# A change to a kernel

A Trainium2 kernel in raw Bass. Each change is traced through the code before it is run; then its result is given, and at the end why.

## The inputs

From the reference program:

~~~python
kernel_name = 'mk_decoder_postln_d2_seqx_r8_53abc7'
~~~

The reference program's inputs, by name, type and shape:

~~~text
x: float32 [32, 64, 256]
ctx_2048: float32 [32, 64, 256]
L0_attn_Wq: float32 [256, 256]
L0_attn_Wk: float32 [256, 256]
L0_attn_Wv: float32 [256, 256]
L0_attn_Wo: float32 [256, 256]
L0_attn_gamma: float32 [16]
L0_attn_beta: float32 [16]
L0_xattn_q_w: float32 [256, 256]
L0_xattn_q_b: float32 [256]
L0_xattn_k_w: float32 [256, 256]
L0_xattn_k_b: float32 [256]
L0_xattn_v_w: float32 [256, 256]
L0_xattn_v_b: float32 [256]
L0_xattn_k_img_w: float32 [256, 256]
L0_xattn_k_img_b: float32 [256]
L0_xattn_v_img_w: float32 [256, 256]
L0_xattn_v_img_b: float32 [256]
L0_xattn_o_w: float32 [256, 256]
L0_xattn_o_b: float32 [256]
L0_xattn_norm_q_w: float32 [256]
L0_xattn_norm_k_w: float32 [256]
L0_xattn_norm_k_img_w: float32 [256]
L0_ffn_Wg: float32 [16, 256]
L0_ffn_W1: float32 [16, 176, 256]
L0_ffn_W3: float32 [16, 176, 256]
L0_ffn_W2: float32 [16, 256, 176]
L0_ffn_Ws1: float32 [352, 256]
L0_ffn_Ws3: float32 [352, 256]
L0_ffn_Ws2: float32 [256, 352]
L1_attn_Wq: float32 [256, 256]
L1_attn_Wk: float32 [256, 64]
L1_attn_Wv: float32 [256, 64]
L1_attn_Wo: float32 [256, 256]
L1_xattn_Wq: float32 [256, 256]
L1_xattn_Wk: float32 [256, 256]
L1_xattn_Wv: float32 [256, 256]
L1_ffn_rw1: float32 [256, 128]
L1_ffn_rw2: float32 [128, 8]
L1_ffn_w1: float32 [8, 256, 1024]
L1_ffn_b1: float32 [8, 1024]
L1_ffn_w2: float32 [8, 1024, 256]
L1_ffn_b2: float32 [8, 256]
~~~

## The kernel

This version passes the check below. Parts that the changes do not touch are left out, as marked.

~~~python
import concourse.bass as bass
from concourse import mybir
from contextlib import ExitStack
import numpy as np
F32 = mybir.dt.float32
BF16 = mybir.dt.bfloat16
U32 = mybir.dt.uint32
ACT = mybir.ActivationFunctionType
ALU = mybir.AluOpType
AX = mybir.AxisListType.X
BATCH, SEQ, DIM = 32, 64, 256
TOKENS = BATCH * SEQ
P = 128
TILES = TOKENS // P
TG = 4
GROUPS = TILES // TG
GTOK = TG * P
KC = DIM // P
PER = P // SEQ
GSEQ = TG * PER
E0, I0, SHARED = 16, 176, 2
EALL = E0 + SHARED
# ... lines 23 to 28 left out
HS, SC = SHARED * I0, 3
class Steps:
    def __init__(self, sem, k=0):
        self.sem, self.k = sem, k
# ... lines 33 to 40 left out
def product(nc, dst, stills, movings):
    n = len(stills)
    for i in range(n):
        last = nc.tensor.matmul(dst, stills[i], movings[i], start=i == 0, stop=i == n - 1)
    return last
def chunks(x, t):
    return [x[:, m, t * P:(t + 1) * P] for m in range(KC)]
class Count:
    def __init__(self, es, nc, name, per=1, step=1, counted=None):
        self.per, self.step = per, step
        self.sem, self.base = (counted.sem, counted.base + counted.total) if counted else (
            es.enter_context(nc.semaphore(name)), 0)
        self.total = PAIRS * per * step
    def at(self, i, k=0):
        return self.base + (i * self.per + k + 1) * self.step
class Banks:
    def __init__(self, es, nc, name, banks, uses):
# ... lines 58 to 60 left out
        self.full = es.enter_context(nc.semaphore(name + "full"))
        self.emptied = {e: es.enter_context(nc.semaphore(name + "emptied" + e)) for e in "AD"}
        self.next = 0
    def bank(self, use):
        return self.banks[self.place[use] % len(self.banks)]
# ... lines 66 to 68 left out
    def before_fill(self, pe, use):
        i = self.place[use]
        assert i == self.next, (use, self.uses[self.next])
        self.next += 1
        if i >= len(self.banks):
            pe.wait_ge(*self.done(i - len(self.banks)))
    def wait_full(self, engine, use):
        engine.wait_ge(self.full, self.place[use] + 1)
    def wait_emptied(self, engine, use):
        engine.wait_ge(*self.done(self.place[use]))
def busy(nc, bank, block, n, blocks=4):
    dst = bank[:, 0:blocks * P].rearrange("p (c k) -> p c k", k=P)
    for _ in range(n):
        nc.tensor.matmul(dst, block, block.unsqueeze(1).broadcast_to([P, blocks, P]), start=True, stop=True)
PAIRS = TILES // 2
PTOK = 2 * P
RG = 4
# ... lines 86 to 98 left out
def layer0(nc, es, io, fx):
    PJ, SB, OB = fx.PJ, fx.SB, fx.OB
    X, XTA = fx.X, fx.XT
    ROUNDS = PAIRS + 2
    def inputs_of(g):
        return {name: [(name, g, i) for i in range(n)] for name, n in
                (("la_q", 2), ("la_k", 2), ("la_var", 1), ("la_v", 2), ("xa_k", 2), ("xa_ks", 1), ("xa_kb", 1),
                 ("xa_v", 2))}
    fill = {(i, s): [] for i in range(-1, ROUNDS) for s in range(4)}
    for g in range(GROUPS):
        n, i = inputs_of(g), 2 * (g - 1)
        if g == 0:
            fill[-1, 0] += n["la_q"] + n["la_k"] + n["la_var"] + n["la_v"]
            fill[0, 0] += n["xa_k"]
            fill[0, 1] += n["xa_ks"]
            fill[0, 2] += n["xa_kb"]
            fill[0, 3] += n["xa_v"]
        else:
            fill[i, 0] += n["la_q"]
            fill[i, 1] += n["la_k"]
            fill[i, 2] += n["la_var"]
            fill[i + 1, 0] += n["la_v"]
# ... lines 121 to 130 stand in the diff
               "xa_v": "D", "la_otr": "A", "la_out": "D", "xa_xtr": "A", "xa_q": "A", "xa_qs": "D", "xa_otr": "A",
               "xa_out": "D", "r_xtr": "A", "r_logit": "D"}
    def la(i):
        return i < PAIRS
    def xa(i):
        return 0 <= i - 1 < PAIRS
    def router(i):
        return 0 <= i - 2 < PAIRS
    uses = list(fill[-1, 0])
    for i in range(ROUNDS):
        uses += fill[i, 0]
        uses += [("r_xtr", i - 2)] * router(i)
        uses += fill[i, 1]
# ... lines 144 to 153 left out
    pj = Banks(es, nc, "l0_pj_", PJ, [(u, emptier[u[0]]) for u in uses])
    def sem(name):
        return es.enter_context(nc.semaphore("l0_" + name))
# ... lines 157 to 161 left out
    ls_full, xs_full, pt_full = count("ls_full"), count("xs_full"), count("pt_full", RG)
    ls_used, xs_used, pt_used = count("ls_used", RG), count("xs_used", RG), count("pt_used", RG)
    lw_ready, xw_ready = count("lw_ready", RG), count("xw_ready", RG)
    lo_full, lo_done, xo_full, xo_done = (count(n, 2) for n in ("lo_full", "lo_done", "xo_full", "xo_done"))
    fx.first_counts = {"pt_full": pt_full, "pt_used": pt_used, "lo_full": lo_full, "lo_done": lo_done,
                       "xo_full": xo_full, "xo_done": xo_done}
# ... lines 168 to 171 left out
    with ExitStack() as mem:
        def sb(name, shape):
            return mem.enter_context(nc.sbuf_tensor("l0_" + name, shape, F32))
        wqk, wv = sb("wqk", [P, KC, 2 * DIM]), sb("wv", [P, KC, DIM])
# ... lines 176 to 181 left out
        XTIN, CT = fx.inputs[:, 0], fx.inputs[:, 1]
        QM, KL = sb("QM", [P, 2, KC, GSEQ, 2, SEQ]), sb("KL", [P, 2, KC, GTOK])
        KX, V, V2 = (sb("KX", [P, 2, KC, GSEQ, 2, SEQ]), sb("V", [P, 2, TG, H16, 2 * 17]),
                     sb("V2", [P, 2, TG, PER, 8, 2 * 17]))
        SQ, SQK = sb("SQ", [P, 2 * KC, GTOK]), sb("SQK", [P, KC, GTOK])
        KR, RKB = sb("KR", [P, KC, GTOK]), sb("RKB", [P, GTOK])
        dq, tk, rk2 = sb("dq", [P, 2, TG, H16]), sb("tk", [P, TG, H16]), sb("rk2", [P, TG, H16])
        ks = sb("ks", [P, TG])
        W, WX, WT = sb("W", [P, RG, 4 * P]), sb("WX", [P, RG, 4 * P]), sb("WT", [P, RG, 4, P])
        O, OT, O2, OT2 = sb("O", [P, 2, DIM]), sb("OT", [P, KC, PTOK]), sb("O2", [P, 2, DIM]), sb("OT2", [P, KC, PTOK])
        XT = sb("XT", [P, KC, PTOK])
        SQQ, QX, qs = sb("SQQ", [P, KC, PTOK]), sb("QX", [P, KC, PTOK]), sb("qs", [P, 2, 2])
        mx, den = sb("mx", [P, RG, 8]), sb("den", [P, 2, H16])
# ... lines 195 to 200 stand in the diff
            @block.sync
            def _(sp):
                sp.dma_start(wnat[:, 0], io["la_wq"].rearrange("(m p) i -> p m i", p=P)).then_inc(ld_w, 16)
# ... lines 204 to 216 stand in the diff
                        "(t p) d -> p t d", p=P)).then_inc(ld_x.sem, 16)
                for i, n in enumerate(("qb", "kb", "nq", "nk")):
                    sp.dma_start(vecs[:, i], io[n]).then_inc(ld_n, 16)
                for dst, src in ((vb, io["vb"]), (ob, io["ob"])):
                    sp.dma_start(dst[:], src).then_inc(ld_n, 16)
                for dst, src in ((wv, io["la_wv"]), (wo, io["la_wo"]), (xwq, io["xa_wq"]), (xwk, io["xa_wk"]),
                                 (xwv, io["xa_wv"]), (xwo, io["xa_wo"]), (wg, io["wg"])):
                    sp.dma_start(dst[:], src.rearrange("(m p) o -> p m o", p=P)).then_inc(ld_n, 16)
                def zero(dst, done, n):
                    sp.dma_start(dst.rearrange("(n p) d -> p n d", p=P),
                                 fx.zeros[:].unsqueeze(1).broadcast_to([P, n, DIM])).then_inc(done, 16)
# ... lines 228 to 259 stand in the diff
            def _(pool):
                nc.gpsimd.memset(V[:], 0.0).then_inc(zeroed, 1)
                nc.gpsimd.memset(V2[:], 0.0).then_inc(zeroed, 1)
# ... lines 263 to 286 left out
                pool.wait_ge(fx.ready, fx.READY)
                pool.wait_ge(ld_n, NLOADS)
                pool.wait_ge(folded, 5)
                for i in range(ROUNDS):
                    if i == PAIRS - 2:
                        pj.wait_full(pool, ("xa_v", GROUPS - 1, 1))
                        nc.gpsimd.memset(fx.S13[:, :, :, HS:], 0.0)
                        nc.gpsimd.memset(fx.S2[:, SC - 1, :], 0.0).then_inc(fx.padded, 1)
                    if la(i):
                        norm_root(i, 0, ln1_stats, ln1_root)
                    for s in range(4):
                        for name, g, _ in fill[i, s]:
# ... lines 299 to 302 left out
                            elif name == "xa_kb":
# ... lines 304 to 312 left out
                    if xa(i):
                        norm_root(i - 1, 1, ln2_stats, ln2_root)
            @block.scalar
            def _(act):
# ... lines 317 to 332 stand in the diff
                            for a in range(2):
                                last = nc.scalar.activation(
                                    QM[:, g % 2, m, :, a, :], pj.bank(use)[:].rearrange("p (s q) -> p s q", s=GSEQ),
                                    ACT.Identity, bias=cbp[:, a:a + 1], scale=par[:, a:a + 1])
                            last.then_inc(pj.emptied["A"], 1)
                        elif name == "la_k":
                            pj.wait_full(act, use)
                            nc.scalar.activation(SQ[:, KC + m, :], pj.bank(use)[:], ACT.Square, bias=cbp[:, 2:3])
                            nc.scalar.activation(KL[:, g % 2, m, :], pj.bank(use)[:], ACT.Identity,
                                                 bias=cbp[:, 2:3]).then_inc(pj.emptied["A"], 1)
                        elif name == "xa_k":
                            pj.wait_full(act, use)
                            if g:
                                act.wait_ge(kx_full.sem, kx_full.at(g - 1))
                            nc.scalar.activation(SQK[:, m, :], pj.bank(use)[:], ACT.Square, bias=cols[:, 1, m:m + 1])
                            nc.scalar.activation(KR[:, m, :], pj.bank(use)[:], ACT.Identity,
                                                 bias=cols[:, 1, m:m + 1]).then_inc(pj.emptied["A"], 1)
                        elif name == "xa_kb":
                            pj.wait_full(act, use)
                            nc.scalar.activation(RKB[:], pj.bank(use)[:], ACT.Copy).then_inc(pj.emptied["A"], 1)
                def turned_pair(use, dst):
                    pj.wait_full(act, use)
                    nc.scalar.activation(dst.rearrange("p m (t q) -> p t m q", t=2),
                                         pj.bank(use)[:].rearrange("p (t m q) -> p t m q", t=2, m=KC),
                                         ACT.Copy).then_inc(pj.emptied["A"], 1)
                def exps(j, which):
                    act.wait_ge(q_root.sem, q_root.at(j))
                    for r in which:
# ... lines 361 to 364 left out
                        last.then_inc(xw_ready.sem, 1)
                inputs(-1, 0)
                for i in range(ROUNDS):
# ... lines 368 to 373 left out
                    if router(i):
                        turned_pair(("r_xtr", i - 2), XTA[:, :, (i - 2) * PTOK:(i - 1) * PTOK])
                    if xa(i):
                        exps(j, (0, 1))
                    inputs(i, 1)
                    if la(i):
                        use = ("la_otr", i)
                        pj.wait_full(act, use)
                        nc.scalar.activation(OT[:].rearrange("p a (c q) -> p c a q", c=2 * PER),
                                             pj.bank(use)[:].rearrange("p (c a q) -> p c a q", c=2 * PER, a=2),
                                             ACT.Copy).then_inc(pj.emptied["A"], 1)
                    inputs(i, 2)
                    if xa(i):
                        exps(j, (2, 3))
                        for r in range(RG):
# ... lines 389 to 394 stand in the diff
                    if xa(i):
                        turned_pair(("xa_otr", j), OT2[:])
                    if la(i):
# ... lines 398 to 403 left out
                        last.then_inc(pj.emptied["A"], 1)
            @block.vector
            def _(dve):
                own = fx.dve_steps
                nc.vector.memset(O[:, 0, 0:P], 1.0).then_inc(idle, 1)
                dve.wait_ge(fx.ready, fx.READY)
# ... lines 410 to 429 left out
                def inputs(i, s):
                    for use in fill[i, s]:
# ... lines 432 to 436 left out
                        if name == "la_var":
                            nc.vector.tensor_scalar(dq[:, g % 2].rearrange("p t h -> p (t h)"), got[:, 0:4 * H16],
                                                    EPS_LN, 16.0 * EPS_LN * EPS_LN, ALU.mult, ALU.add)
                            nc.vector.tensor_scalar(tk[:].rearrange("p t h -> p (t h)"), got[:, 4 * H16:8 * H16],
                                                    1.0 / D16, EPS_LN, ALU.mult, ALU.add).then_inc(pj.emptied["D"], 1)
                            pj.wait_emptied(dve, use)
                            own(dve, nc.vector.reciprocal(rk2[:], tk[:]))
                        elif name == "la_v":
# ... lines 445 to 454 left out
                            last.then_inc(pj.emptied["D"], 1)
                        elif name == "xa_ks":
                            nc.vector.tensor_scalar(ks[:], got[:, 0:TG], DIM * EPS_RMS, None,
                                                    ALU.add).then_inc(pj.emptied["D"], 1)
                        else:
# ... lines 460 to 466 left out
                            last.then_inc(pj.emptied["D"], 1)
                def outputs(p, full, done, to, extra):
                    for t in range(2):
                        dve.wait_ge(full.sem, full.at(p, t))
# ... lines 471 to 480 left out
                def moments(use, p, n, stats):
                    pj.wait_full(dve, use)
                    both = X[:, pair_tiles(p), :]
                    nc.vector.tensor_tensor(both, pj.bank(use)[:].rearrange("p (t d) -> p t d", t=2), both,
                                            ALU.add).then_inc(pj.emptied["D"], 1)
# ... lines 486 to 508 left out
                for i in range(ROUNDS):
# ... lines 510 to 527 left out
                    if router(i):
                        use = ("r_logit", i - 2)
                        pj.wait_full(dve, use)
                        nc.vector.tensor_copy(fx.LG[:, pair_tiles(i - 2), :], pj.bank(use)[:, 0:2 * E0].rearrange(
                            "p (t e) -> p t e", t=2)).then_inc(pj.emptied["D"], 1)
# ... lines 533 to 545 left out
                    if la(i):
                        use = ("xa_qs", i)
                        pj.wait_full(dve, use)
                        nc.vector.tensor_scalar(qs[:, i % 2], pj.bank(use)[:, 0:2], DIM * EPS_RMS, None,
                                                ALU.add).then_inc(pj.emptied["D"], 1)
# ... lines 551 to 553 left out
            def _(pe):
                pe.wait_ge(idle, 1)
                busy(nc, PJ[0], O[:, 0, 0:P], 3)
                pe.wait_ge(fx.ready, fx.READY)
# ... lines 558 to 578 left out
                def variances(g, t):
                    bank = pj.bank(("la_var", g, 0))
                    for s in range(PER):
                        for m in range(KC):
                            for a in range(2):
                                at = t * H16 + 8 * m + s
                                tok = slice(t * P + s * SEQ, t * P + (s + 1) * SEQ)
                                nc.tensor.matmul(bank[a * SEQ:(a + 1) * SEQ, at:at + 7:2], SQ[:, m, tok],
                                                 fx.hm16[:, a:8:2], start=True, stop=True)
                    for m in range(KC):
                        at = 4 * H16 + t * H16 + 8 * m
# ... lines 590 to 617 stand in the diff
                            last = product(nc, bank[:], [xwk[:, m, n * P:(n + 1) * P] for m in range(KC)],
                                           [CT[:, m, :] for m in range(KC)])
                        elif name == "xa_ks":
                            pj.wait_emptied(pe, ("xa_k", g, 1))
                            for t in range(TG):
                                last = product(nc, bank[:, t:t + 1], chunks(SQK, t), [fx.ones[:, 0:1]] * KC)
                        elif name == "xa_kb":
                            pe.wait_ge(k_root.sem, k_root.at(g))
                            for t in range(TG):
                                last = nc.tensor.matmul(bank[:, t * P:(t + 1) * P], ks[:, t:t + 1].broadcast_to([P, P]),
                                                        fx.ident[:], start=True, stop=True)
# ... lines 629 to 638 left out
                        last.then_inc(pj.full, 1)
                def turn_pair(use, src):
# ... lines 641 to 644 left out
                    last.then_inc(pj.full, 1)
                def out_pair(use, turned, w):
# ... lines 647 to 650 left out
                    last.then_inc(pj.full, 1)
                inputs(-1, 0)
                for i in range(ROUNDS):
                    j = i - 1
                    g, gx = i // 2, j // 2
                    if la(i):
                        pj.wait_emptied(pe, ("la_k", g, 1))
                        if i >= 2:
                            pe.wait_ge(pt_used.sem, pt_used.at(i - 2, RG - 1))
# ... lines 660 to 663 left out
                    if xa(i):
                        pj.wait_emptied(pe, ("xa_q", j))
                        pe.wait_ge(kx_full.sem, kx_full.at(gx))
                        if la(i):
                            pe.wait_ge(ls_used.sem, ls_used.at(i, RG - 1))
                        else:
                            pe.wait_ge(pt_used.sem, pt_used.at(j - 1, RG - 1))
# ... lines 671 to 675 left out
                    if la(i):
                        pe.wait_ge(lw_ready.sem, lw_ready.at(i, RG - 1))
                        pj.wait_emptied(pe, ("la_v", g, 1))
# ... lines 679 to 689 left out
                    inputs(i, 1)
# ... lines 691 to 693 left out
                    if router(i):
                        use = ("r_logit", i - 2)
                        pj.before_fill(pe, use)
                        pj.wait_emptied(pe, ("r_xtr", i - 2))
                        for t in range(2):
                            last = product(nc, pj.bank(use)[:, t * E0:(t + 1) * E0], chunks(XTA, 2 * (i - 2) + t),
                                           [wg[:, m, :] for m in range(KC)])
                        last.then_inc(pj.full, 1)
# ... lines 702 to 724 stand in the diff
                        pj.wait_emptied(pe, ("xa_v", gx, 1))
                        if la(i):
                            pe.wait_ge(lo_done.sem, lo_done.at(i, 1))
                        for t in range(2):
# ... lines 729 to 741 left out
                    if la(i):
# ... lines 743 to 748 left out
                        last.then_inc(pj.full, 1)
# ... lines 750 to 752 left out
                    if la(i):
# ... lines 754 to 758 left out
                        last.then_inc(pj.full, 1)
I32 = mybir.dt.int32
class Route:
# ... lines 762 to 778 left out
        self.need, self.key, self.exp, self.rank, self.after = (sb(n, [P, 1]) for n in
                                                                ("need", "key", "exp", "rank", "after"))
        self.diag, self.less = sb("diag", [P, P]), sb("less", [P, P])
        self.vals, self.req, self.last = sb("vals", [P, 3, slot_tiles]), sb("req", [P, TILES]), sb("last", [P, 1])
        self.table = sb("table", [P, 3, slot_tiles], I32)
        self.tslot, self.texp, self.tneed = (self.table[:, i, :] for i in range(3))
        self.ready = sb("ready", [P, TILES], I32)
        sem = lambda n: es.enter_context(nc.semaphore(x + n))
# ... lines 787 to 880 left out
    def order_on_dve(self, nc, dve, slot_no, ident, tile_row, key_bank, table_bank, fill=None, fills=((), ())):
# ... lines 882 to 924 left out
    def ready_on_dve(self, nc, dve, ident, req_bank, ready_bank, ahead, fill=None, fills=((), ())):
# ... lines 926 to 949 left out
        v.tensor_copy(self.ready[:], ready_bank[:, 0:TILES]).then_inc(self.placed, 1)
    def ready_on_pe(self, nc, pe, ones, ident, req_bank, ready_bank, between=None):
        pe.wait_ge(self.steps.sem, self.req_step)
        nc.tensor.transpose(req_bank[0:TILES, 0:P], self.req[:], ident[:]).then_inc(self.counted, 1)
# ... lines 954 to 959 left out
def tile_pipeline(engine, step, n, visits=(), done=0):
    for at, visit in (*visits, (n - PEEL, None)):
# ... lines 962 to 979 left out
def add_rows(nc, pool, fx, t, own, fetch=None):
# ... lines 981 to 984 left out
        last = nc.gpsimd.tensor_scalar(rows[:, k], rows[:, k], fx.wt0[:, t, k:k + 1], 1.0, ALU.mult, ALU.mult)
# ... lines 986 to 993 left out
        self.wq, self.wk, self.wv = sb("wq", [P, KC, DIM]), sb("wk", [P, KC, DIM]), sb("wv", [P, KC, SEQ])
# ... lines 995 to 1023 left out
def moe0(nc, es, io, fx):
# ... lines 1025 to 1028 left out
    with ExitStack() as mem:
        def sb(name, shape, dt=F32):
            return mem.enter_context(nc.sbuf_tensor("m0_" + name, shape, dt))
        def sem(name):
            return es.enter_context(nc.semaphore("m0_" + name))
# ... lines 1034 to 1036 left out
        S13, S2 = fx.S13, fx.S2
# ... lines 1038 to 1043 left out
        ld_sh, ld_w, padded = fx.ld_sh, sem("ld_w"), fx.padded
# ... lines 1045 to 1055 left out
        with nc.Block() as block:
            @block.sync
            def _(sp):
                for b in range(2):
                    sp.sem_inc(stored[b], 16)
                sp.wait_ge(fx.slots_zeroed, 32)
                for m in range(KC):
                    sp.dma_start(W13[:, m], io["w13"][m, :, 0:E0, :]).then_inc(ld_w, 16)
                sp.dma_start(W2A[:], io["w2"][0:P, 0:E0, :]).then_inc(ld_w, 16)
                sp.wait_ge(padded, 2)
                sp.dma_start(W2B[0:KI], io["w2"][P:I0, 0:E0, :]).then_inc(ld_w, 16)
                sp.wait_ge(r.placed, 2)
                def load(j, b, checked=None):
                    if checked is not None:
                        need = sp.value_load(r.tneed[0:1, bass.ds(checked, 1)], min_val=1, max_val=TILES)
                    s = sp.value_load(r.tslot[0:1, bass.ds(j, 1)], min_val=0, max_val=NT - 1)
                    sp.wait_ge(t_full, j + 1)
                    if checked is not None:
                        sp.wait_ge(in_place, need)
                    sp.dma_start(XG[:, b, :].unsqueeze(1), slots[:, bass.ds(s, 1), :]).then_inc(ld_x[b], 16)
# ... lines 1076 to 1096 left out
            def _(pool):
                nc.gpsimd.memset(HT, 0.0)
                nc.gpsimd.memset(W2B[:], 0.0).then_inc(padded, 1)
# ... lines 1100 to 1106 left out
                pool.wait_ge(fx.slots_zeroed, 32)
# ... lines 1108 to 1129 left out
                def may_fetch(t):
                    pool.wait_ge(y_used, pool.value_load(r.ready[0:1, t:t + 1], min_val=3, max_val=NT + 2))
# ... lines 1132 to 1148 left out
            def _(act):
                act.wait_ge(padded, 2)
                for g in range(GROUPS):
                    for c in range(SC):
# ... lines 1153 to 1158 left out
                        nc.scalar.activation(US[:, n % 2, :], BT[1][:], ACT.Copy).then_inc(sh_used, 1)
# ... lines 1160 to 1183 left out
                def step(j, b, ahead):
                    if follows(ahead, 3):
                        rows(j + 3, b + 3)
                    if follows(ahead, 2):
                        silu(j + 2, b + 2)
                    if follows(ahead, 1):
                        turned_product(j + 1, b + 1)
                    store(j, b)
                def load(j, b):
                    need = act.value_load(r.tneed[0:1, j:j + 1], min_val=1, max_val=TILES)
                    s = act.value_load(r.tslot[0:1, j:j + 1], min_val=0, max_val=NT - 1)
                    act.wait_ge(t_full, j + 1)
                    act.wait_ge(in_place, need)
                    act.dma_start(XG[:, b, :].unsqueeze(1), slots[:, bass.ds(s, 1), :]).then_inc(ld_x[b], 16)
# ... lines 1198 to 1212 left out
            def _(dve):
# ... lines 1214 to 1232 left out
                def product(j, b):
                    dve.wait_ge(gate, j + 1)
                    nc.vector.tensor_tensor(H[:, b % 2, :], BU[b % 2][:, I0:IW], SG[:, b % 2, :],
                                            ALU.mult).then_inc(h_done, 1)
                def step(j, b, ahead):
                    if follows(ahead, 2):
                        product(j + 2, b + 2)
                    dve.wait_ge(y_full, j + 1)
                    dve.wait_ge(stored[b % 2], 8 * (j + (2 - b % 2)))
                    nc.vector.tensor_copy(Y[:, b % 2, :], BY[b % 2][:, 0:DIM]).then_inc(y_used, 1)
# ... lines 1243 to 1247 left out
            def _(pe):
# ... lines 1249 to 1299 left out
                def step(j, b, ahead):
                    if follows(ahead, 3):
                        rows(j + 3, (b + 3) % 4)
                    if follows(ahead, 2):
                        gate_up(j + 2, b + 2)
                    if follows(ahead, 1):
                        turn_product(j + 1, b + 1)
                    e = expert(j)
                    if not follows(ahead, 2):
                        pe.wait_ge(y_used, j - 1)
                    pe.wait_ge(ht_used, j + 1)
                    nc.tensor.matmul(BY[b % 2][:, 0:DIM], HT[:, b % 2, 0, :], W2A[:, bass.ds(e, 1), :],
                                     start=True, stop=False)
                    nc.tensor.matmul(BY[b % 2][:, 0:DIM], HT[:, b % 2, 1, :], W2B[:, bass.ds(e, 1), :],
                                     start=False, stop=True).then_inc(y_full, 1)
# ... lines 1315 to 1328 left out
def layer1(nc, es, io, fx):
    PJ, SB, OB, X = fx.PJ, fx.SB, fx.OB, fx.X
    ROUNDS = range(-1, PAIRS + 2)
# ... lines 1332 to 1349 left out
    pj = Banks(es, nc, "l1_pj_", PJ, [(u, "D" if u[0] in ("sa_out", "xb_out", "xb_q", "r1_logit") else "A") for u in uses])
    def sem(name):
        return es.enter_context(nc.semaphore("l1_" + name))
# ... lines 1353 to 1359 left out
    pt_full, pt_used, lo_full, lo_done, xo_full, xo_done = (
        count(n, fx.first_counts[n].per, counted=fx.first_counts[n]) for n in (
            "pt_full", "pt_used", "lo_full", "lo_done", "xo_full", "xo_done"))
# ... lines 1363 to 1370 left out
    with ExitStack() as mem:
        def sb(name, shape, dt=F32):
            return mem.enter_context(nc.sbuf_tensor("l1_" + name, shape, dt))
        first = fx.l1
        wq, wk, wv, wo, xwq = first.wq, first.wk, first.wv, first.wo, first.xwq
# ... lines 1376 to 1378 left out
        XT = sb("XT", [P, KC, PTOK])
        QS, KMS = sb("QS", [P, KC, PTOK]), sb("KMS", [P, KC, 2 * PER, 2, SEQ])
        VS, VX = sb("VS", [P, 2, 2, PER, 8, 2 * 17]), sb("VX", [P, 2, 2, H32, 2 * 9])
        W, WT = sb("W", [P, RG, 4 * P]), sb("WT", [P, RG, 4, P])
        WX = sb("WX", [P, 2, RG, KC, 4, SEQ])
        O2, O, OT = sb("O2", [P, 2, DIM]), fx.GA[:, 1, 0:2], fx.GA[:, 1, 2:4]
        OT2 = sb("OT2", [P, 2, 2, PER, SEQ])
        SQ, SQK = sb("SQ", [P, 2, DIM]), sb("SQK", [P, 2, DIM])
# ... lines 1387 to 1392 left out
        def xtr(p):
            lo = max(p - 1, 0) * PTOK
# ... lines 1395 to 1397 left out
        with nc.Block() as block:
            @block.sync
            def _(sp):
                def keys_and_values(p):
                    for n in range(2):
                        sp.dma_start(KV[:, p % 2, n], fx.kv[p * PTOK:(p + 1) * PTOK, n * DIM:(n + 1) * DIM].rearrange(
                            "(t p) d -> p t d", p=P)).then_inc(fx.ld_kc[p % 2], 16)
# ... lines 1405 to 1413 left out
            def _(pool):
# ... lines 1415 to 1462 left out
            def _(act):
# ... lines 1464 to 1576 left out
            def _(dve):
# ... lines 1578 to 1681 left out
            def _(pe):
# ... lines 1683 to 1865 left out
def moe1(nc, es, io, fx):
    NS, CH = fx.NS1, I1 // P
    E2 = 2 * E1
    HC, WB, CHECKED = CH // 2, 4, 12
    AHEAD, LAG, POOL_WRITES = 2, 2, PAIRS - 2
    with ExitStack() as mem:
        def sb(name, shape):
            return mem.enter_context(nc.sbuf_tensor("m1_" + name, shape, F32))
        def sem(name):
            return es.enter_context(nc.semaphore("m1_" + name))
        X = fx.X
# ... lines 1877 to 1879 left out
        w1, w2 = sb("w1", [P, WB, KC, I1]), fx.w2
# ... lines 1881 to 1906 left out
        with nc.Block() as block:
            @block.sync
            def _(sp):
# ... lines 1910 to 1917 left out
                def load(j, b, checked):
                    if checked:
                        need = sp.value_load(r.tneed[0:1, bass.ds(j, 1)], min_val=1, max_val=TILES)
                    s = slot(j)
                    sp.wait_ge(t_full, j + 1)
                    if checked:
                        sp.wait_ge(in_place, need)
                    sp.dma_start(XG[:, b, :].unsqueeze(1), slots[:, bass.ds(s, 1), :]).then_inc(ld_x[b], 16)
# ... lines 1926 to 1933 left out
                def step(j, b, ahead, checked=False):
                    if follows(ahead, 6):
                        load(j + 6, (b + 2) % 4, checked)
                    if follows(ahead, WB):
                        load_w1(j + WB, b, 2 * j + 4)
                    s = slot(j)
                    sp.wait_ge(stored[(b + 1) % 2], 8 * j + (16 if b % 2 == 0 else 24))
                    sp.sem_inc(finished, 1)
                    sp.wait_ge(y_used, j + 1)
                    sp.dma_start(rows_out[:, bass.ds(s, 1), :], Y[:, b % 2, :].unsqueeze(1)).then_inc(stored[b % 2], 16)
# ... lines 1944 to 1958 left out
            def _(pool):
# ... lines 1960 to 2002 left out
            def _(act):
# ... lines 2004 to 2017 left out
                def step(j, b, ahead):
                    if follows(ahead, 2):
                        rows(j + 2, b)
                    if follows(ahead, 1):
                        gelu(j + 1, b + 1)
                    act.wait_ge(y_full, j + 1)
                    act.wait_ge(stored[b % 2], 8 * (j + (2 - b % 2)))
                    nc.scalar.activation(Y[:, b % 2, :], BY[b % 2][:, 0:DIM], ACT.Copy).then_inc(y_used, 1)
                def load(j):
                    need = act.value_load(r.tneed[0:1, j:j + 1], min_val=1, max_val=TILES)
                    s = act.value_load(r.tslot[0:1, j:j + 1], min_val=0, max_val=NS - 1)
                    act.wait_ge(in_place, need)
                    act.dma_start(XG[:, j, :].unsqueeze(1), slots[:, bass.ds(s, 1), :]).then_inc(ld_x[j], 16)
# ... lines 2031 to 2047 left out
            def _(dve):
# ... lines 2049 to 2120 left out
            def _(pe):
# ... lines 2122 to 2162 left out
                def up(j, b):
                    pe.wait_ge(t_used, j + 1)
                    pe.wait_ge(ld_w1[b], 8 * (j - b) + 32)
                    for i in range(2):
                        pe.wait_ge(h_gelu, 2 * j + i + 1)
                        for c in range(HC):
                            for m in range(KC):
                                lo = (i * HC + c) * P
# ... lines 2171 to 2174 left out
                def step(j, b, ahead):
                    if follows(ahead, 2):
                        rows(j + 2, (b + 2) % 4)
                    if follows(ahead, 1):
                        up(j + 1, (b + 1) % 4)
                    e = expert(j)
                    for i in range(2):
                        pe.wait_ge(h_gelu, 2 * j + i + 3)
                        for c in range(i * HC, (i + 1) * HC):
                            last = nc.tensor.matmul(BY[b % 2][:, 0:DIM], HT[:, b % 2, c, :],
                                                    w2[:, bass.ds(e, 1), c, :], start=c == 0, stop=c == CH - 1)
                    last.then_inc(y_full, 1)
# ... lines 2187 to 2200 left out
def decoder(nc, io):
    es = ExitStack()
    with es:
        fx = Fixed()
        def sb(name, shape):
            return es.enter_context(nc.sbuf_tensor(name, shape, F32))
        banks = [es.enter_context(nc.psum_tensor(f"bank{i}", [P, 512], F32)) for i in range(8)]
        fx.PJ, fx.SB, fx.OB = banks[0:2], banks[2:6], banks[6:8]
        fx.ident, fx.ones = sb("ident", [P, P]), sb("ones", [P, P])
        fx.cmask = sb("cmask", [P, SEQ])
        fx.cneg = sb("cneg", [P, SEQ])
        fx.hm16 = sb("hm16", [P, 8])
        fx.hm8 = sb("hm8", [P, 16])
        fx.neghalf, fx.epsln, fx.epsrms = sb("neghalf", [P, 1]), sb("epsln", [P, 1]), sb("epsrms", [P, 1])
        fx.NS0 = (TOKENS * TOP0 + E0 * (P - 1)) // P
        fx.NS1 = (TOKENS * TOP1 + E1 * (P - 1)) // P
        rows = fx.NS0 * P
        fx.xs, fx.ys = (nc.dram_tensor(n, (rows, DIM), F32).ap() for n in ("xs", "ys"))
        fx.xs1, fx.ys1 = (nc.dram_tensor(n, (rows, DIM), F32).ap() for n, rows in
                          (("xs1", fx.NS1 * P), ("ys1", fx.NS1 * P)))
        fx.kv = nc.dram_tensor("kv", (TOKENS, 2 * DIM), F32).ap()
        fx.kv_kept, fx.ld_kc = ([es.enter_context(nc.semaphore(f"{n}{b}")) for b in range(2)] for n in ("kv_kept", "ld_kc"))
        fx.tri = sb("tri", [P, NGRP, NGRP])
        fx.last_first = sb("last_first", [P, E0])
        fx.before = sb("before", [P, P])
        fx.thresholds = sb("thresholds", [P, TILES])
        fx.tile_row = sb("tile_row", list(io["tile_row"].shape))
        fx.slot_no = sb("slot_no", [P, 2])
        fx.dve_steps, fx.pool_steps = (Steps(es.enter_context(nc.semaphore(n))) for n in ("dve_steps", "pool_steps"))
        fx.slots_zeroed = es.enter_context(nc.semaphore("slots_zeroed"))
        fx.slots_zeroed1 = es.enter_context(nc.semaphore("slots_zeroed1"))
        fx.LG1 = sb("LG1", [P, TILES, E1])
        early = es.enter_context(ExitStack())
        fx.zeros, fx.LG = (early.enter_context(nc.sbuf_tensor(n, shape, F32, side="right")) for n, shape in (
            ("zeros", [P, DIM]), ("LG", [P, TILES, E0])))
        fx.inputs, fx.S2 = (early.enter_context(nc.sbuf_tensor(n, shape, F32, side="right")) for n, shape in (
            ("inputs", [P, 2, KC, GTOK]), ("S2", [P, SC, DIM])))
        fx.S13 = fx.inputs[:].rearrange("p a m t -> p (a m t)")[:, 0:KC * 2 * SC * P].rearrange(
            "p (m i h) -> p m i h", m=KC, i=2)
        fx.HT = fx.inputs[:].rearrange("p a m t -> p (a m t)")[:, KC * 2 * SC * P:].rearrange(
            "p (b c t) -> p b c t", b=2, c=2)
        fx.padded, fx.ld_sh = (es.enter_context(nc.semaphore(n)) for n in ("padded", "ld_sh"))
        (fx.pos0, fx.wt0), (fx.pos1, fx.wt1) = (
            (es.enter_context(nc.sbuf_tensor(n + "pos", [P, TILES, k], U32)), sb(n + "wt", [P, TILES, k]))
            for n, k in (("r0_", TOP0), ("r1_", TOP1)))
        fx.ready = es.enter_context(nc.semaphore("constants"))
        fx.READY = 15 * 16
        with nc.Block() as block:
            @block.scalar
            def _(act):
# ... lines 2251 to 2256 left out
        fx.X, fx.GA = sb("X", [P, TILES, DIM]), sb("GA", [P, 2, TOP0, DIM])
        with ExitStack() as turned:
            fx.XT = turned.enter_context(nc.sbuf_tensor("XT", [P, KC, TOKENS], F32))
# ... lines 2260 to 2263 left out
            fx.w2 = es.enter_context(nc.sbuf_tensor("w2", [P, E1, I1 // P, DIM], F32, side="right"))
# ... lines 2265 to 2267 left out
def layouts(a):
# ... lines 2269 to 2299 left out
    kv = np.concatenate([a["L1_xattn_Wk"], a["L1_xattn_Wv"]])
# ... lines 2301 to 2304 left out
    w13 = np.concatenate(both, 1)
    ar["w13"] = w13.transpose(2, 0, 1).reshape(KC, P, EALL, 2 * I0)
    w2 = np.concatenate([a["L0_ffn_W2"], a["L0_ffn_Ws2"].reshape(DIM, SHARED, I0).transpose(1, 0, 2)])
# ... lines 2308 to 2321 left out
    io = {}
    for name, v in arrays.items():
        io[name] = nc.dram_tensor("in_" + name, v.shape, mybir.dt.from_np(v.dtype), kind="ExternalInput").ap()
# ... lines 2325 to 2328 left out
~~~

## The check

Each version is built for the chip and then run in the instruction-level simulator with its race detector on. The run must end, and the outputs must be finite and agree with the reference within bounds. A version can fail by a data race, a semaphore race, a deadlock, NaN or inf, wrong values, a read of memory that it has not written, or a refusal by the build. The simulator fills memory that was never written with NaN and refuses most reads of bytes that still belong to an earlier tile.

## Change 1, to the kernel above

~~~diff
--- before.py
+++ after.py
@@ -121,10 +121,15 @@
             fill[i + 1, 1] += n["xa_k"]
             fill[i + 1, 2] += n["xa_ks"]
             fill[i + 1, 3] += n["xa_kb"] + n["xa_v"]
-    kv_tiles = iter(range(TILES))
-    for i, counts in ((PAIRS - 2, (1, 1, 1, 1)), (PAIRS - 1, (1, 2, 1, 1)), (PAIRS, (2, 1, 1, 1)), (PAIRS + 1, (2, 0, 0, 0))):
+    kv_tiles = iter(("kv", t, 0) for t in range(TILES))
+    among = {0: ("la_v", 0, 0)}
+    for g in range(1, GROUPS):
+        front, among[g] = next(kv_tiles), next(kv_tiles)
+        fill[2 * (g - 1), 2] = [front] + fill[2 * (g - 1), 2] + [among[g]]
+    KV_EARLY = 2 * (GROUPS - 1)
+    for i, counts in ((PAIRS - 2, (2, 1, 1, 1)), (PAIRS - 1, (2, 1, 1, 1)), (PAIRS, (0, 0, 0, 0))):
         for s, n in enumerate(counts):
-            fill[i, s] += [("kv", next(kv_tiles), 0) for _ in range(n)]
+            fill[i, s] += [next(kv_tiles) for _ in range(n)]
     def context_at(p):
         return 16 * (p // 2 + 1 + (p % 2 == 0))
     emptier = {"kv": "A", "la_q": "A", "la_k": "A", "la_var": "D", "la_v": "D", "xa_k": "A", "xa_ks": "D", "xa_kb": "A",
@@ -195,6 +200,8 @@
         st, mv, rs = sb("st", [P, 2, 2, 6]), sb("mv", [P, 2, 2, 2]), sb("rs", [P, 2, 2])
         kvw = fx.GA[:, 0].rearrange("p k d -> p (k d)").rearrange("p (m o) -> p m o", m=KC)
         KC_T = fx.GA[:, 1].rearrange("p k d -> p (k d)").rearrange("p (b m t) -> p b m t", b=2, m=KC)
+        def kv_staged(t):
+            return (XTA[:, t % 2, TOKENS - GTOK:] if t < KV_EARLY else SQK[:, t % 2, :])
         wnat = SQ[:].rearrange("p (n m) o -> p n m o", n=2)[:, :, :, 0:DIM]
         vecs = KR[:].rearrange("p m (v d) -> p (m v) d", d=DIM)
         with nc.Block() as block:
@@ -204,13 +211,10 @@
                 sp.dma_start(wnat[:, 1], io["la_wk"].rearrange("(m p) i -> p m i", p=P)).then_inc(ld_w, 16)
                 sp.dma_start(centre[:], io["centre"]).then_inc(ld_w, 16)
                 sp.dma_start(gb[:], io["gb"]).then_inc(ld_w, 16)
-                def load(g):
-                    if g:
-                        pj.wait_full(sp, ("la_v", g - 1, 1))
+                def load_channels(g):
                     sp.dma_start(XTIN, io["xT"][:, g * GTOK:(g + 1) * GTOK].rearrange(
                         "(m p) t -> p m t", p=P)).then_inc(ld_xt.sem, 16)
-                    if g:
-                        pj.wait_full(sp, ("xa_v", g - 1, 1))
+                def load_context(g):
                     sp.dma_start(CT, io["cT"][:, g * GTOK:(g + 1) * GTOK].rearrange(
                         "(m p) t -> p m t", p=P)).then_inc(ld_c.sem, 16)
                     sp.dma_start(X[:, g * TG:(g + 1) * TG, :], io["x"][g * GTOK:(g + 1) * GTOK, :].rearrange(
@@ -228,32 +232,44 @@
                 def context(p):
                     sp.dma_start(KC_T[:, p % 2], io["cT"][:, p * PTOK:(p + 1) * PTOK].rearrange(
                         "(m p) t -> p m t", p=P)).then_inc(fx.ld_kc[p % 2], 16)
-                load(0)
-                load(1)
-                sp.wait_ge(fx.ready, fx.READY)
-                zero(fx.xs, fx.slots_zeroed, fx.NS0)
-                load(2)
-                zero(fx.ys, fx.slots_zeroed, fx.NS0)
-                load(3)
-                zero(fx.xs1, fx.slots_zeroed1, fx.NS1)
-                zero(fx.ys1, fx.slots_zeroed1, fx.NS1)
+                def shared_weights():
+                    sp.wait_ge(fx.padded, 1)
+                    for m in range(KC):
+                        for i in range(2):
+                            sp.dma_start(fx.S13[:, m, i, 0:HS].rearrange("p (e h) -> p e h", e=SHARED),
+                                         io["w13"][m, :, E0:EALL, i * I0:(i + 1) * I0]).then_inc(fx.ld_sh, 16)
+                    for c, lo, n, e, at in ((0, 0, P, 0, 0), (1, 0, I0 - P, 0, P), (1, I0 - P, 2 * P - I0, 1, 0),
+                                            (2, 0, HS - 2 * P, 1, 2 * P - I0)):
+                        sp.dma_start(fx.S2[lo:lo + n, c, :], io["w2"][at:at + n, E0 + e, :]).then_inc(fx.ld_sh, 16)
+                load_channels(0)
+                load_context(0)
                 sp.dma_start(kvw, io["xb_wkv"].rearrange("(m p) o -> p m o", p=P)).then_inc(fx.ld_kc[0], 16)
                 context(0)
                 context(1)
-                pj.wait_full(sp, ("xa_v", GROUPS - 1, 1))
-                sp.wait_ge(fx.padded, 1)
-                for m in range(KC):
-                    for i in range(2):
-                        sp.dma_start(fx.S13[:, m, i, 0:HS].rearrange("p (e h) -> p e h", e=SHARED),
-                                     io["w13"][m, :, E0:EALL, i * I0:(i + 1) * I0]).then_inc(fx.ld_sh, 16)
-                for c, lo, n, e, at in ((0, 0, P, 0, 0), (1, 0, I0 - P, 0, P), (1, I0 - P, 2 * P - I0, 1, 0),
-                                        (2, 0, HS - 2 * P, 1, 2 * P - I0)):
-                    sp.dma_start(fx.S2[lo:lo + n, c, :], io["w2"][at:at + n, E0 + e, :]).then_inc(fx.ld_sh, 16)
-                for t in range(TILES):
-                    pj.wait_emptied(sp, ("kv", t, 0))
-                    sp.dma_start(fx.kv[t * P:(t + 1) * P, :], SQK[:, t % 2, :]).then_inc(fx.kv_kept[t % 2], 16)
-                    if t % 2 and t // 2 + 2 < PAIRS:
-                        context(t // 2 + 2)
+                for name, g, n in [use for i in range(-1, ROUNDS) for s in range(4) for use in fill[i, s]]:
+                    use = name, g, n
+                    if name == "kv":
+                        pj.wait_emptied(sp, use)
+                        sp.dma_start(fx.kv[g * P:(g + 1) * P, :], kv_staged(g)).then_inc(fx.kv_kept[g % 2], 16)
+                        if g % 2 and g // 2 + 2 < PAIRS:
+                            context(g // 2 + 2)
+                    elif use == ("la_v", g, 1) and g + 1 < GROUPS:
+                        pj.wait_full(sp, use)
+                        load_channels(g + 1)
+                    elif use == ("xa_v", g, 1):
+                        pj.wait_full(sp, use)
+                        if g + 1 < GROUPS:
+                            load_context(g + 1)
+                            if g == 0:
+                                sp.wait_ge(fx.ready, fx.READY)
+                                zero(fx.xs, fx.slots_zeroed, fx.NS0)
+                            elif g == 1:
+                                zero(fx.ys, fx.slots_zeroed, fx.NS0)
+                            else:
+                                zero(fx.xs1, fx.slots_zeroed1, fx.NS1)
+                                zero(fx.ys1, fx.slots_zeroed1, fx.NS1)
+                        else:
+                            shared_weights()
                 for b in range(2):
                     sp.wait_ge(fx.kv_kept[b], 16 * TILES // 2)
             @block.gpsimd
@@ -317,16 +333,18 @@
                 act.wait_ge(fx.ready, fx.READY)
                 act.wait_ge(folded, 5)
                 act.wait_ge(zeroed, 3)
-                def inputs(i, s):
+                def inputs(i, s, later=False):
                     for use in fill[i, s]:
                         name, g, m = use
+                        if (use in among.values()) != later:
+                            continue
                         if name == "kv":
                             pj.wait_full(act, use)
                             if g >= 2:
                                 act.wait_ge(fx.kv_kept[g % 2], 16 * (g // 2))
-                            else:
+                            if g == KV_EARLY:
                                 pj.wait_full(act, ("xa_ks", GROUPS - 1, 0))
-                            nc.scalar.activation(SQK[:, g % 2, :], pj.bank(use)[:], ACT.Copy).then_inc(pj.emptied["A"], 1)
+                            nc.scalar.activation(kv_staged(g), pj.bank(use)[:], ACT.Copy).then_inc(pj.emptied["A"], 1)
                         elif name == "la_q":
                             pj.wait_full(act, use)
                             nc.scalar.activation(SQ[:, m, :], pj.bank(use)[:], ACT.Square, bias=cbp[:, 2:3])
@@ -389,6 +407,7 @@
                             act.wait_ge(pt_full.sem, pt_full.at(j, r))
                             nc.scalar.activation(WT[:, r].rearrange("p c q -> p (c q)"), SB[r][:],
                                                  ACT.Copy).then_inc(pt_used.sem, 1)
+                    inputs(i, 2, True)
                     inputs(i, 3)
                     if la(i):
                         turned_pair(("xa_xtr", i), XT[:])
@@ -590,28 +609,46 @@
                         last = nc.tensor.matmul(bank[:, at:at + 8], SQ[:, KC + m, t * P:(t + 1) * P],
                                                 fx.hm16[:], start=True, stop=True)
                     return last
+                def keys_and_values(use):
+                    t = use[1]
+                    pe.wait_ge(fx.ld_kc[t // 2 % 2], context_at(t // 2))
+                    return product(nc, pj.bank(use)[:], chunks(KC_T[:, t // 2 % 2], t % 2), [kvw[:, m, :] for m in range(KC)])
+                def values(use):
+                    _, g, n = use
+                    for t in range(2):
+                        last = product(nc, pj.bank(use)[:, t * DIM:(t + 1) * DIM], chunks(XTIN, 2 * n + t),
+                                       [wv[:, m, :] for m in range(KC)])
+                    return last
+                def variance_steps(g, step):
+                    pj.wait_emptied(pe, ("la_k", g, 1))
+                    pj.before_fill(pe, ("la_var", g, 0))
+                    for t in range(TG):
+                        step(t)
+                        last = variances(g, t)
+                        if t == 1:
+                            pj.before_fill(pe, among[g])
+                            (values if g == 0 else keys_and_values)(among[g])
+                    last.then_inc(pj.full, 2)
                 def inputs(i, s):
                     for use in fill[i, s]:
                         name, g, n = use
+                        if use in among.values():
+                            continue
+                        if name == "la_var":
+                            variance_steps(g, lambda t: None)
+                            continue
                         pj.before_fill(pe, use)
                         bank = pj.bank(use)
                         if name == "kv":
-                            pe.wait_ge(fx.ld_kc[g // 2 % 2], context_at(g // 2))
-                            last = product(nc, bank[:], chunks(KC_T[:, g // 2 % 2], g % 2), [kvw[:, m, :] for m in range(KC)])
+                            last = keys_and_values(use)
                         elif name in ("la_q", "la_k"):
                             if use == ("la_q", g, 0):
                                 pe.wait_ge(ld_xt.sem, ld_xt.at(g))
                             at = (DIM if name == "la_k" else 0) + n * P
                             last = product(nc, bank[:], [wqk[:, m, at:at + P] for m in range(KC)],
                                            [XTIN[:, m, :] for m in range(KC)])
-                        elif name == "la_var":
-                            pj.wait_emptied(pe, ("la_k", g, 1))
-                            for t in range(TG):
-                                last = variances(g, t)
                         elif name == "la_v":
-                            for t in range(2):
-                                last = product(nc, bank[:, t * DIM:(t + 1) * DIM], chunks(XTIN, 2 * n + t),
-                                               [wv[:, m, :] for m in range(KC)])
+                            last = values(use)
                         elif name == "xa_k":
                             if n == 0:
                                 pe.wait_ge(ld_c.sem, ld_c.at(g))
@@ -702,23 +739,23 @@
                     if la(i):
                         pj.wait_emptied(pe, ("la_otr", i))
                         out_pair(("la_out", i), OT, wo)
-                    beside = xa(i) and [u for u in fill[i, 2] if u[0] == "la_var"]
+                    def turn_weights(r):
+                        pe.wait_ge(xw_ready.sem, xw_ready.at(j, r))
+                        for c in range(4):
+                            last = nc.tensor.transpose(SB[r][:, c * P:(c + 1) * P], WX[:, r, c * P:(c + 1) * P],
+                                                       fx.ident[:])
+                        last.then_inc(pt_full.sem, 1)
+                    beside = xa(i) and any(u[0] == "la_var" for u in fill[i, 2])
                     if beside:
-                        pj.before_fill(pe, beside[0])
-                        pj.wait_emptied(pe, ("la_k", beside[0][1], 1))
+                        front, (_, g_next, _), _ = fill[i, 2]
+                        pj.before_fill(pe, front)
+                        keys_and_values(front).then_inc(pj.full, 1)
+                        variance_steps(g_next, turn_weights)
                     else:
                         inputs(i, 2)
-                    if xa(i):
-                        for r in range(RG):
-                            pe.wait_ge(xw_ready.sem, xw_ready.at(j, r))
-                            for c in range(4):
-                                last = nc.tensor.transpose(SB[r][:, c * P:(c + 1) * P], WX[:, r, c * P:(c + 1) * P],
-                                                           fx.ident[:])
-                            last.then_inc(pt_full.sem, 1)
-                            if beside:
-                                last = variances(beside[0][1], r)
-                    if beside:
-                        last.then_inc(pj.full, 1)
+                        if xa(i):
+                            for r in range(RG):
+                                turn_weights(r)
                     inputs(i, 3)
                     if xa(i):
                         pe.wait_ge(pt_used.sem, pt_used.at(j, RG - 1))
~~~

### Trace

1. The hunks, in order.
 - Schedule: `kv_tiles` yields uses. `among[0] = ("la_v",0,0)`; for g=1..3 one kv goes at the front and one at the back of `fill[2*(g-1),2]`. `KV_EARLY = 6`. The later counts change.
 - `kv_staged(t)`: XTA columns from `TOKENS - GTOK` for t<6, else SQK.
 - SP: loads are split and reordered, and one loop over all fill uses issues kv stores, loads, zeroing and shared weights.
 - ACT: `inputs(i, s, later)` skips or selects `among` uses; the kv copy writes `kv_staged`.
 - PE: `keys_and_values`, `values` and `variance_steps` are new; `among` fills come after t==1; `full` rises by 2.
 - PE round: `beside` now fills front, then the variances with the weight turns.

2. Constants: TOKENS 2048, TILES 16, GROUPS 4, GTOK 512, PAIRS 8, ROUNDS 10, PTOK 256. Early kv tiles are (0,1) in fill[0,2], (2,3) in fill[2,2], (4,5) in fill[4,2]. Later counts: i=6 gives 2,1,1,1 = 5 (6..10); i=7 gives 2,1,1,1 = 5 (11..15). Total 6+10 = 16, and `next` is called exactly 16 times. Round 8 gets none.

3. Does `fill[0,2]` lose `xa_kb` of group 0? The list is `[front] + fill[0,2] + [among]`. At g=0 `fill[0,2]` received `xa_kb`; at g=1, i=0, `la_var` of group 1 is added. So fill[0,2] = kv0, xa_kb 0, la_var 1, kv1: four entries. fill[2,2] holds la_var 2 from g=2 (i=2), and xa_ks of g=1 sits at fill[1,2], so fill[2,2] = kv2, la_var 2, kv3. fill[4,2] has the same form. The unpacking `front, (_, g_next, _), _ = fill[i, 2]` needs three entries; `beside` requires xa(i), i≥1, so only i=2 and 4 take it. It fits.

4. Does PE fill in Banks order (`assert i == self.next`)? fill[-1,0] = la_q, la_q, la_k, la_k, la_var 0, la_v 0, la_v 1. `variance_steps(0)` calls before_fill on la_var, then on la_v 0 after t==1, and la_v 0 is skipped later. Order holds. In round 0, kv0, xa_kb, la_var 1, kv1 also match. For i=2: front, la_var, kv3. The build assert is satisfied, taking the omitted `uses` lines as appending fill[i,2] in list order.

5. Bank arithmetic: PJ has two banks. While la_var occupies one, the among use takes the other. Before_fill(among) at place p waits on done(p-2). For i=2 that is front kv2, emptied by ACT. ACT reaches kv2 in `inputs(i,2)`, before `exps(j,(2,3))`. PE at that point has done turn_weights(0) and (1), needing xw_ready of r 0 and 1, which ACT supplies through `exps(j,(0,1))` earlier. Question: does ACT's kv2 copy block on something PE does later? It waits full for kv2, which PE signalled before variance_steps, and kv_kept[0] ≥ 16 from kv0's store. That store is SP, after kv0 was emptied. No cycle in these lines.

6. Does `full` rise safely? la_var and among share one `last.then_inc(pj.full, 2)` at the last variance matmul. Matmuls complete in program order, so among's product is done as well. Counting: front +1, la_var and among +2. A consumer waiting place+1 sees both at once. DVE drains la_var while, for g=1..3, ACT drains among, in different banks. The increments all come from PE in order.

7. ACT's among copies: `inputs(2,2,True)` runs after exps (2,3) and the WT copies. WT waits pt_full(j, 3), set by turn_weights(3), which precedes variances(3). Then among waits full. At i=2 the order on ACT is kv2, exps, WT, kv3. PE's turn_weights(2) needs xw_ready 2 from exps, which needs only earlier items. For DVE, la_var sits at slot 2. No cycle.
 Emptied order in `done`: it counts per engine. ACT's own sequence of emptied among "A" uses must follow place order. Between kv2 and kv3 lie no other ACT empties, since exps and WT do not touch pj. la_var is "D". For i=-1 the among use la_v 0 is emptied by D, after la_var in fill order, with DVE code unchanged.

8. On ACT, `use in among.values()` with la_v 0: it has no branch on ACT, so skipping is harmless. `inputs(-1,0)` has no later call and needs none. For kv1 in round 0, `inputs(0,2,True)` runs after `if xa(i)`, which is false.

9. PE at i=0: `inputs(0,2)` gives kv0, xa_kb, la_var 1. before_fill(la_var) waits kv0 emptied; before_fill(kv1) waits xa_kb emptied by ACT in the non-later pass. `pj.wait_emptied(pe, ("la_k",1,1))` precedes. la_k 1 is in fill[0,1], already issued. Fine.

10. Group 0 `values(("la_v",0,0))` now runs in the middle of la_var. It reads XTIN, after la_q's ld_xt wait, and wv. A wv wait (ld_n) on PE would stand in the omitted lines 558 to 578; wqk folding precedes those products, and the printed la_v branch had no wait of its own, so the wait stands earlier on PE.

11. SP order. Program order: loads 0, kvw, contexts 0 and 1, then the loop. la_v(0,1) full → load_channels(1). xa_v(0,1) is in fill[0,3] but kv0 and kv1 are in fill[0,2]: SP waits for kv1 emptied, stores, then context(2) and so on. la_v(1,1) is in fill[1,0], la_q 1 is in fill[0,0] and needs load_channels(1), issued after la_v(0,1). No block.
 The X tiles ride with load_context(g). Before, X was loaded there too. load_context(g+1) waits xa_v(g,1) full.
 Context(2) overwrites KC_T[0] after kv1 is emptied, so both PE reads of KC_T[0] (tiles 0, 1) are complete. context_at(2) = 16*(1+1+1) = 48: ld_kc[0] gets kvw, context 0, context 2 = 48. context_at(0)=32 needs kvw + context 0. context_at(1)=16. Good; context(2) cannot be issued before kv0 consumed its wait.
 kvw lives in `fx.GA[:,0]`, loaded early; GA was allocated beforehand and used that way.

12. kv_staged early: XTA[:, t%2, 1536:2048]. XTA is [P, KC, 2048]. r_xtr writes `(i-2)*256` up: columns 1536 on are pair 6, at i=8. Early kv stores: kv5 at round 4. ACT's r_xtr at round 8 must follow the DMA reads of kv4 and kv5. kv6 waits kv_kept[0] ≥ 48 (kv0, 2, 4), kv7 waits kv_kept[1] ≥ 48. Both are ACT waits at round 6, before round 8. Closed.
 Does another party read XTA's tail early? wrk of the folding uses SQ and KR; the omitted lines show nothing.

13. KV_EARLY = 6: kv6 waits `xa_ks 3` full, for SQK. Is xa_ks 3 before kv6 in order? Group 3 has i=4: fill[5,2] holds xa_ks 3; kv6 is fill[6,0]. kv7 writes SQK[:,1] after on ACT, in order. kv8 waits kv_kept[0] ≥ 64. kv_kept increments: kv_kept[b] from two DMAs in flight? kv6 is copied only after kv4's store, so one at a time per semaphore. Final wait 128 = 8*16.

14. Shared weights: issued at xa_v(3,1), in fill[5,3], full wait, then padded ≥ 1. Pool memsets S13 at i == PAIRS-2 = 6, after xa_v 3 full. Does SP blocking there deadlock? Pool reaches round 6 only after norm_root for rounds 5, which need DVE statistics of ACT and PE work. SP meanwhile has no kv6 store pending until round 6. PE's kv work in round 6: kv8 in fill[6,1] waits kv6 emptied, ACT's kv8 waits kv6 stored by SP, and SP waits Pool's padded. Pool at round 6 memsets first, after finishing `norm_root(4,1)` of round 5, whose statistics come from DVE moments of round 5. xa_out of pair 4 is in round 5, filled before round 6's uses. No dependence on kv8. Pool has no `la_k`-style work in round 5 needing SP.
 S13 lies over inputs, XTIN and CT: XTIN's last reader la_v(3,1) is in fill[5,0], CT's last is xa_v(3,1). Covered.

15. zero's old `ready` wait stays for g==0; `zeros` is ready before later ones. Counts: slots_zeroed gets two × 16 = 32 and slots_zeroed1 32 (xs1, ys1 at g==2 only; g==3 takes the else). xs and ys are one each. DMAs from other semaphores: unchanged.
 ld_xt, ld_c, ld_x at(g): one load per group per semaphore; load_channels(1) issued after la_q 0 passed its wait. ld_c(1) after xa_v(0,1). ld_x for X: previously load(1) equally waited; X(g=1) first use is round 2 moments.

16. X and DVE: X(g=1) loads after xa_v(0,1), as before, but now behind kv0/kv1 stores. No other ACT read.

17. PSUM: turn_weights writes SB[r], variances write PJ. The `lo`/WX order is unchanged: xw_ready per r. In the non-beside path la_var never coincides with xa. Row tiles: variance matmuls with K=128 use all rows; column halves go to one bank, in queue order. `start=True` groups there are single matmuls; the among product in the other bank is not affected by their clears.

18. The weighing: counts, fill order and waits agree, and no cycle appears. The riskiest new access is the staging in XTA's tail, closed by kv6 and kv7's kv_kept waits (48) before r_xtr of round 8. A remaining doubt is the omitted DVE and bank lines. The forecast is a pass.

Verdict before the run: it passes the check (chance of passing: 80 in 100).

### Result

The version passed the check. It also gave the right result on a Trainium2 chip.

## Why change 1 passed

A near version deadlocked:

~~~text
DeadlockException: Deadlock detected!
simulate(): machine quiescent with 55 timeline(s) still parked — deadlock:
  core 0 I-1022: parked on SemWait { wait: SyncWait { sync_type: semaphore, id: 111, ant_name: Some("l0_pj_full"), wait_mode: sem_ge_imm, wait_value: Some(50), wait_reg: None }, receive_overhead_ns: 7 }
  core 0 I-126: parked on SemWait { wait: SyncWait { sync_type: semaphore, id: 112, ant_name: Some("l0_pj_emptiedA"), wait_mode: sem_ge_imm, wait_value: Some(31), wait_reg: None }, receive_overhead_ns: 0 }
[cut]
~~~

From that version to this one:

~~~diff
--- before.py
+++ after.py
@@ -334,7 +334,9 @@
                 act.wait_ge(folded, 5)
                 act.wait_ge(zeroed, 3)
-                def inputs(i, s):
+                def inputs(i, s, later=False):
                     for use in fill[i, s]:
                         name, g, m = use
+                        if (use in among.values()) != later:
+                            continue
                         if name == "kv":
                             pj.wait_full(act, use)
@@ -406,4 +408,5 @@
                             nc.scalar.activation(WT[:, r].rearrange("p c q -> p (c q)"), SB[r][:],
                                                  ACT.Copy).then_inc(pt_used.sem, 1)
+                    inputs(i, 2, True)
                     inputs(i, 3)
                     if la(i):
~~~

The risk is the back kv tile in round 2 (and 4). On PE its product sits inside `variance_steps(g_next, turn_weights)`, and `last.then_inc(pj.full, 2)` announces it only after `turn_weights(3)`. Turns 2 and 3 wait for `xw_ready`, which ACT raises in `exps(j, (2, 3))`. ACT must therefore not wait for that tile before those exps. `if (use in among.values()) != later: continue` skips it in `inputs(i, 2)`, and `inputs(i, 2, True)` takes it after the `WT` copies.

The near version lacks both. ACT then waits for kv3 in `inputs(2, 2)`, ahead of `exps(j, (2, 3))`, while PE waits for those exps: a cycle. Counting places in fill order (7, 18 and 15 uses before round 2, then 8 with la_out, taking one use of each left-out pair item) puts kv2, la_var and kv3 at 48, 49 and 50, so `l0_pj_full` at 50 is la_var, which DVE empties and which the same `last.then_inc(pj.full, 2)` announces; kv3 needs 51. The 31st ACT emptying is kv3, so I-126 is likely SP's `pj.wait_emptied(sp, use)`. The message names no engine, and the cut part is not shown.

The rule comes from the code's waits and from each engine's queue running in program order. That the near version would hang a chip was not run.

The trace in hindsight. Step 7 decided it: "the order on ACT is kv2, exps, WT, kv3" is the order that the near version lacks, though the step did not spell out the cycle.

Step 14 is false at "kv8 in fill[6,1] waits kv6 emptied". By the printed `uses` order, kv6, kv7, r_xtr, kv8, the use two places earlier is kv7. The conclusion stands. Step 12's "wrk of the folding" names nothing printed; the views over SQ and KR are `wnat` and `vecs`.

Steps 4, 10, 12 and 15 lean partly on left-out lines: the rest of `uses`, PE's wait for `wv`, early users of XTA, and the first use of X. The pass settles these doubts for the simulator, and the chip gave the right result.

To carry over. When a product's full signal is postponed behind other work on PE, check that the engine emptying it does not wait for it before issuing what that other work needs.
